# A change to a kernel

A Trainium2 kernel in raw Bass. Each change is traced through the code before it is run; then its result is given, and at the end why.

## The inputs

From the reference program:

~~~python
kernel_name = 'mk_seq_postln_d1_jaxref_r8_fe6ef7'
_drawn_inputs = setup_inputs
def setup_inputs(seed: int=0):
    np.random.seed(seed)
    _w = jnp.asarray
    def _L0_attn_setup():
        import jax, jax.numpy as jnp
        import numpy as np
        D = 128
        H = 16
        DH = D // H
        key = jax.random.key(seed)
        ks = jax.random.split(key, 7)
        s = 0.02
        return {'z': jax.random.normal(ks[0], (8, 128, D), dtype=jnp.float32), 'ln_w': jnp.ones((D,), dtype=jnp.float32), 'ln_b': jnp.zeros((D,), dtype=jnp.float32), 'W_qkv': jax.random.normal(ks[1], (D, 3 * D), dtype=jnp.float32) * s, 'b_qkv': jnp.zeros((3 * D,), dtype=jnp.float32), 'W_proj': jax.random.normal(ks[2], (D, D), dtype=jnp.float32) * s, 'b_proj': jnp.zeros((D,), dtype=jnp.float32)}
    _L0_attn_in = _L0_attn_setup()
    def _L0_ffn_setup():
        import jax, jax.numpy as jnp
        import numpy as np
        D = 128
        N_EXP = 8
        TOP_K = 1
        key = jax.random.key(seed)
        ks = jax.random.split(key, 7)
        s = 0.02
        return {'x': jax.random.normal(ks[0], (4, 256, D), jnp.float32), 'gate_w': jax.random.normal(ks[1], (D, N_EXP), jnp.float32) * s, 'gate_b': jnp.zeros((N_EXP,), jnp.float32), 'w1': jax.random.normal(ks[2], (N_EXP, D, 4 * D), jnp.float32) * s, 'b1': jnp.zeros((N_EXP, 4 * D), jnp.float32), 'w2': jax.random.normal(ks[3], (N_EXP, 4 * D, D), jnp.float32) * s, 'b2': jnp.zeros((N_EXP, D), jnp.float32)}
    _L0_ffn_in = _L0_ffn_setup()
    _d = {'L0_attn_z': _L0_attn_in['z'], 'L0_attn_ln_w': _L0_attn_in['ln_w'], 'L0_attn_ln_b': _L0_attn_in['ln_b'], 'L0_attn_W_qkv': _L0_attn_in['W_qkv'], 'L0_attn_b_qkv': _L0_attn_in['b_qkv'], 'L0_attn_W_proj': _L0_attn_in['W_proj'], 'L0_attn_b_proj': _L0_attn_in['b_proj'], 'L0_ffn_gate_w': _L0_ffn_in['gate_w'], 'L0_ffn_gate_b': _L0_ffn_in['gate_b'], 'L0_ffn_w1': _L0_ffn_in['w1'], 'L0_ffn_b1': _L0_ffn_in['b1'], 'L0_ffn_w2': _L0_ffn_in['w2'], 'L0_ffn_b2': _L0_ffn_in['b2']}
    _x0 = _d['L0_attn_z']
    _d['L0_attn_z'] = jax.random.normal(jax.random.fold_in(jax.random.key(seed), 1), (8, 512, 128), dtype=_x0.dtype)
    del _x0
    return _d
def setup_inputs(seed=0):
    import zlib
    import numpy as np
    out = dict(_drawn_inputs(seed))
    spreads = {'L0_attn_ln_w': (1.0, 0.6),
     'L0_attn_ln_b': (0.0, 0.8),
     'L0_attn_b_qkv': (0.0, 0.665),
     'L0_attn_b_proj': (0.0, 0.1),
     'L0_ffn_gate_b': (0.0, 0.5),
     'L0_ffn_b1': (0.0, 0.8),
     'L0_ffn_b2': (0.0, 0.474)}
    factors = {'L0_attn_W_qkv': 8.0,
     'L0_attn_W_proj': 4.265,
     'L0_ffn_gate_w': 3.063,
     'L0_ffn_w1': 5.991,
     'L0_ffn_w2': 5.461}
    for name, (base, spread) in spreads.items():
        noise = np.random.default_rng([zlib.crc32(name.encode()), seed]).standard_normal(out[name].shape)
        drawn = base * np.exp(spread * noise) if base else spread * noise
        out[name] = jnp.asarray(drawn.astype(out[name].dtype))
    for name, factor in factors.items():
        out[name] = (out[name] * factor).astype(out[name].dtype)
    return out
~~~

## The kernel

This version passes the check below. Parts that the changes do not touch are left out, as marked.

~~~python
import concourse.bass as bass
from concourse import mybir
from contextlib import ExitStack
F32 = mybir.dt.float32
BF16 = mybir.dt.bfloat16
I32 = mybir.dt.int32
U32 = mybir.dt.uint32
ALU = mybir.AluOpType
ACT = mybir.ActivationFunctionType
AX = mybir.AxisListType
P = 128
B, S, D = 8, 512, 128
H, DH = 16, 8
E, FF = 8, 512
QB = S // P
TILES = B * QB
GRP = 4
NG = H // GRP
UNITS = B * NG
PARTS = 3
ROWS = PARTS * PARTS * DH
KROWS = 96
HW = 32
EPS = 1e-5
SCALE = DH ** -0.5
ROW = D + 2
CAP = TILES * P + P
STEP = 4
NT = -(-(TILES + E - 1) // STEP) * STEP
FC = FF // P
PROJECT_AT = {(1, 1): 0, (1, 2): 1, (1, 3): 2, (2, 1): 3}
RESIDUAL_AT = {(1, 2): 0, (1, 3): 1, (2, 0): 2, (2, 2): 3}
FAR = 1 << 20
ROUND = 1.5 * 2.0 ** 23
def build(nc, z, ln_w, ln_b, w_qk, w_v, b_qk, b_v, w_proj, b_proj, gate_w, gate_b, w1, b1, w2, b2, out):
    ctx = ExitStack()
    with ctx:
        def sb(name, shape, dt=F32):
            return ctx.enter_context(nc.sbuf_tensor(name, shape, dt))
        def sem(name):
            return ctx.enter_context(nc.semaphore(name))
        q_parts = nc.dram_tensor("q_parts", (B, PARTS * DH, H, S), BF16).ap()
        k_parts = nc.dram_tensor("k_parts", (B, 5 * DH, H, S), BF16).ap()
        routed = nc.dram_tensor("routed", (E * CAP, ROW), F32).ap()
        ident = sb("ident", [P, P])
# ... lines 46 to 65 left out
        x_sb = sb("x_sb", [P, TILES, D])
        v_all = sb("v_all", [P, TILES, D])
        mv = sb("mv", [P, TILES, 2])
        ve = sb("ve", [P, TILES])
        rstd = sb("rstd", [P, TILES])
        zstats = sb("zstats", [P, TILES, 6])
        zn = sb("zn", [P, 2, QB, D])
# ... lines 73 to 75 left out
        qs = sb("qs", [KROWS, NG, GRP, S], BF16)
        ks = sb("ks", [KROWS, NG, GRP, S], BF16)
        vs = sb("vs", [P, NG, QB, GRP, HW])
        negm = sb("negm", [P, QB, GRP])
        negm_r = sb("negm_r", [P, QB, GRP])
        negm_p = sb("negm_p", [P, QB, PARTS, GRP], BF16)
        mrow = sb("mrow", [PARTS * GRP, S], BF16)
        probs = sb("probs", [P, 2 * GRP, S])
        oT = sb("oT", [P, NG, S])
        rec = sb("rec", [P, H])
        o_sb = sb("o_sb", [P, QB, D])
        oT_sb = sb("oT_sb", [P, P])
        y_sb = sb("y_sb", [P, QB, ROW])
        ystats = sb("ystats", [P, QB, 6])
        ymean, yvar, yrstd = (sb(n, [P, QB]) for n in ("ymean", "yvar", "yrstd"))
        mom = sb("mom", [P, 4, QB])
        x1T = sb("x1T", [P, S])
        logits, shifted, ex, is_top, cand = (sb(n, [P, QB, E]) for n in
                                             ("logits", "shifted", "ex", "is_top", "cand"))
        top, total, found = (sb(n, [P, QB]) for n in ("top", "total", "found"))
        onehot = sb("onehot", [P, QB, E], BF16)
        ranks = sb("ranks", [P, 2, QB, E])
        base = sb("base", [P, QB + 1, E])
        place = sb("place", [P, QB, E])
        slot = sb("slot", [P, QB], U32)
        token = sb("token", [P, QB])
        pad_slot = sb("pad_slot", [P, E], U32)
        numbers = sb("numbers", [P, 2 * E + 1 + 2 * NT], I32)
# ... lines 104 to 108 left out
        after, after_w = sb("after", [1, NT, E - 1]), sb("after_w", [1, NT, E - 1])
# ... lines 110 to 123 left out
        ps = ctx.enter_context(nc.psum_tensor("ps", [P, 8, 512], F32))
        MISC = 7
# ... lines 126 to 136 left out
        sm = {n: sem(n) for n in names}
# ... lines 138 to 145 left out
        LOAD = 16 * 7
        STORE = 16 * 3
        NP = 10
        block = ctx.enter_context(nc.Block())
        def heads(rows_):
            return rows_[:, :].rearrange("p (o n) -> p o n", o=1).to_broadcast([PARTS, GRP, S])
        def moments(eng, st, mean, var, sem_, before):
            sq, dif, dd, both = (mom[:, k, :] for k in range(4))
            eng.tensor_tensor(sq, st[:, :, 2], st[:, :, 5], ALU.add).then_inc(sem_, 1)
            eng.tensor_tensor(dif, st[:, :, 1], st[:, :, 4], ALU.subtract).then_inc(sem_, 1)
            eng.tensor_tensor(both, st[:, :, 1], st[:, :, 4], ALU.add).then_inc(sem_, 1)
            eng.wait_ge(sem_, before + 3)
            eng.tensor_scalar(mean, both, 0.5, None, ALU.mult).then_inc(sem_, 1)
            eng.tensor_tensor(dd, dif, dif, ALU.mult).then_inc(sem_, 1)
            eng.wait_ge(sem_, before + 5)
            eng.tensor_scalar(dd, dd, 0.25, EPS, ALU.mult, ALU.add).then_inc(sem_, 1)
            eng.wait_ge(sem_, before + 6)
            eng.tensor_scalar(sq, sq, 1.0 / D, None, ALU.mult).then_inc(sem_, 1)
            eng.wait_ge(sem_, before + 7)
            eng.tensor_tensor(var, dd, sq, ALU.add).then_inc(sem_, 1)
        MOMENTS = 8
# ... lines 167 to 198 left out
            def mrow_out(v, g):
                sp.wait_ge(sm["mrow_ok"], v + 1)
                for a in range(PARTS):
                    sp.dma_start(qs[ROWS + a:ROWS + a + 1, g, :, :], mrow[GRP * a:GRP * (a + 1), :])\
                      .then_inc(mrow_in[g], 16)
# ... lines 204 to 214 left out
            def slots(b, first, last, later, stored):
                for g in range(NG):
                    s = NG * b + g
                    if not (last and g > 0):
                        if not (first and g == 0):
                            sp.wait_ge(sm["pair_ok"], 2 * QB * s)
                        if g == 1 and first:
                            load(b + 1, 0, lambda: sp.wait_ge(parts_out[1], STORE))
                        elif g == 1:
                            load(b + 1, 0, lambda: sp.wait_ge(parts_out[0], STORE * (b + 1)))
                        else:
                            load(b + (g + 3) // NG, (g + 3) % NG)
                    if not (last and g == NG - 1):
                        mrow_out(s + 1, (g + 1) % NG)
                    if g == 0 and stored:
                        sp.wait_ge(sm["later_lo"], 2 * b)
                        store_parts(b + 1, 0)
# ... lines 232 to 242 left out
            def first_row(i):
                return sp.value_load(table[0:1, 0, bass.ds(i, 1)], min_val=0, max_val=E * CAP - P)
            def load_x(i, k, at):
                sp.dma_start(rows_x[:, k, :], routed[bass.ds(at, P), 0:D]).then_inc(rowsx_in[k], 16)
            def load_rows(i, k, at):
                sp.dma_start(rows[:, k, :], routed[bass.ds(at, P), :]).then_inc(rows_in[k], 16)
# ... lines 249 to 263 left out
        def _(pool):
# ... lines 265 to 274 left out
            def rstd_of(b):
                r = slice(QB * b, QB * (b + 1))
                pool.wait_ge(sm["stat_ok"], b + 1)
                pool.tensor_scalar(ve[:, r], mv[:, r, 1], EPS, None, ALU.add).then_inc(sm["ve_ok"], 1)
                pool.wait_ge(sm["ve_ok"], b + 1)
                pool.tensor_tensor(rstd[:, r], ve[:, r], half[:, :], ALU.pow).then_inc(sm["rstd_ok"], 1)
# ... lines 281 to 296 left out
            pool.memset(pad_row[:, 0:D + 1], 0.0)
            pool.memset(pad_row[:, D + 1:ROW].bitcast(I32), FAR).then_inc(sm["numbers_ok"], 1)
            pool.wait_ge(sm["numbers_ok"], 3)
            pool.tensor_copy(base[:, QB, :], numbers_f[:, 0:E]).then_inc(sm["ranks_copied"], 1)
            pool.tensor_copy(y_sb[:, :, D + 1].bitcast(I32), token[:, :]).then_inc(sm["token_ok"], 1)
            def values(b, g):
                src = v_all[:, bass.ds(QB * b, QB), GRP * DH * g:GRP * DH * (g + 1)]
                pool.tensor_copy(vs[:, g, :, :, 0:DH], src.rearrange("p c (j d) -> p c j d", d=DH))\
                    .then_inc(sm["vs_ok"], 1)
            pool.wait_ge(sm["consts"], 5)
# ... lines 307 to 309 left out
            pool.wait_ge(pr["v_all_ok"][1], 1)
            for b in range(2, B):
                rstd_of(b)
            def twice(a):
                xb = x_sb[:, bass.ds(QB * (a + 2), QB), :]
                pool.wait_ge(sm["later_zn"], a + 1)
                pool.tensor_tensor(xb, xb, xb, ALU.add).then_inc(sm["later_twice"], 1)
                pool.wait_ge(sm["later_twice"], a + 1)
                pool.tensor_tensor(xb, xb, bp_sb[:, :].rearrange("p (o d) -> p o d", o=1)
                                   .to_broadcast([P, QB, D]), ALU.add).then_inc(sm["later_zb"], 1)
            def later_rests(a):
                for side in range(2):
                    pool.wait_ge(sm["later_hi"], 2 * a + side + 1)
                    pool.tensor_tensor(rest[:, 1, side], rest[:, 0, side], parts[:, 0, side, 0],
                                       ALU.subtract).then_inc(sm["later_rest"], 1)
            def later_lows(a):
                for side in range(2):
                    pool.wait_ge(sm["later_mid"], 2 * a + side + 1)
                    pool.tensor_tensor(parts[:, 0, side, 2], rest[:, 1, side], parts[:, 0, side, 1],
                                       ALU.subtract).then_inc(sm["later_lo"], 1)
            def norm_of(ob):
                pool.wait_ge(sm["ystat_ok"], QB * (ob + 1))
                moments(pool, ystats, ymean[:, :], yvar[:, :], sm["mom_link"], MOMENTS * ob)
                pool.wait_ge(sm["mom_link"], MOMENTS * (ob + 1))
                pool.tensor_tensor(yrstd[:, :], yvar[:, :], half[:, :], ALU.pow).then_inc(sm["yrstd_ok"], 1)
            def route(ob, last):
                PL = QB + 7
                def link(op, n):
                    op.then_inc(sm["place_link"], 1)
                    pool.wait_ge(sm["place_link"], PL * ob + n)
                pool.wait_ge(sm["ranks_copied"], ob + 2)
                link(pool.tensor_copy(base[:, 0, :], base[:, QB, :]), 1)
                for t in range(QB):
                    link(pool.tensor_tensor(base[:, t + 1, :], base[:, t, :], ranks[:, 1, t, :], ALU.add), t + 2)
                link(pool.tensor_tensor(place[:, :, :], base[:, 0:QB, :], ranks[:, 0, :, :], ALU.add), QB + 2)
                link(pool.tensor_tensor(place[:, :, :], place[:, :, :], onehot[:, :, :], ALU.mult), QB + 3)
                for n, w in ((4, 4), (5, 2), (6, 1)):
                    link(pool.tensor_tensor(place[:, :, 0:w], place[:, :, 0:w], place[:, :, w:2 * w], ALU.add),
                         QB + n)
                link(pool.tensor_copy(slot[:, :], place[:, :, 0]), QB + 7)
                pool.wait_ge(sm["weight_ok"], ob + 1)
                pool.wait_ge(sm["x1_ok"], ob + 1)
                for t in range(QB):
                    pool.indirect_dma_start(routed[:, :], bass.IndirectOffsetOnAxis(ap=slot[:, t:t + 1], axis=0),
                                            y_sb[:, t, :], None).then_inc(sm["routed_out"], 16)
                if not last:
                    pool.tensor_scalar(token[:, :], token[:, :], float(S), None, ALU.add)\
                        .then_inc(sm["token_link"], 1)
                    pool.wait_ge(sm["routed_out"], 16 * QB * (ob + 1))
                    pool.wait_ge(sm["token_link"], ob + 1)
                    pool.tensor_copy(y_sb[:, :, D + 1].bitcast(I32), token[:, :]).then_inc(sm["token_ok"], 1)
            def slots(b, first, last, later):
                for g in range(NG):
                    if not (first and g == 0) and not (last and g > 0):
                        pool.wait_ge(sm["pv_ok"], QB * (NG * b + g))
                        values(b if g == 0 else b + 1, (g - 1) % NG)
                    if g == 2:
                        if not first:
                            norm_of(b - 1)
                        if later:
                            twice(b)
                    if g == 3:
                        if later:
                            later_rests(b)
                            later_lows(b)
                        if not first:
                            route(b - 1, False)
            for b in range(B):
                slots(b, b == 0, b == B - 1, b < B - 2)
            norm_of(B - 1)
            route(B - 1, True)
            pool.tensor_scalar(pad_slot[:, :], base[:, QB, :], numbers_f[:, 2 * E:2 * E + 1], None, ALU.add)\
                .then_inc(sm["pads_ok"], 1)
            pool.wait_ge(sm["pads_ok"], 1)
# ... lines 384 to 400 left out
        def _(dve):
            V = nc.vector
            def z_stats(b):
                dve.wait_ge(z_in[b], 16)
                for t in range(QB):
                    V.bn_stats(zstats[:, QB * b + t, :], x_sb[:, QB * b + t, :]).then_inc(sm["stat_link"], 1)
                dve.wait_ge(sm["stat_link"], QB * b + QB)
                for t in range(QB):
                    last = V.bn_aggr(mv[:, QB * b + t, :], zstats[:, QB * b + t, :])
                last.then_inc(sm["stat_ok"], 1)
            def zn_of(b, k):
                for t in range(QB):
                    last = V.tensor_scalar(zn[:, k, t, :], x_sb[:, bass.ds(QB * b + t, 1), :]
                                           .rearrange("p o d -> p (o d)"), mv[:, bass.ds(QB * b + t, 1), 0],
                                           rstd[:, bass.ds(QB * b + t, 1)], ALU.subtract, ALU.mult)
                return last
# ... lines 417 to 444 left out
                                       .rearrange("p (o d) -> p o d", o=1).to_broadcast([P, QB, D]),
                                       op0=ALU.mult, op1=ALU.add)
            z_stats(2)
            def maximum(v, j, qb):
                n = GRP * QB * v + QB * j + qb
                if j == 0 and qb == 0 and not (isinstance(v, int) and v == 0):
                    dve.wait_ge(sm["nm_ok"], v)
                dve.wait_ge(sm["max_ok"], n + 1)
                V.tensor_reduce(negm[:, qb, j:j + 1], ps[:, 4 + qb % 2, :], AX.X, ALU.max, negate=True)\
                 .then_inc(sm["max_used"], 1)
            def split_maxima(v):
                dve.wait_ge(sm["max_used"], GRP * QB * (v + 1))
                if not (isinstance(v, int) and v == 0):
                    dve.wait_ge(sm["mT_ok"], v)
                hi, mid, lo = (negm_p[:, :, a, :] for a in range(PARTS))
                V.tensor_copy(hi, negm[:, :, :]).then_inc(sm["nm_link"], 1)
                dve.wait_ge(sm["nm_link"], 3 * v + 1)
                V.tensor_tensor(negm_r[:, :, :], negm[:, :, :], hi, ALU.subtract).then_inc(sm["nm_link"], 1)
                dve.wait_ge(sm["nm_link"], 3 * v + 2)
                V.tensor_copy(mid, negm_r[:, :, :]).then_inc(sm["nm_link"], 1)
                dve.wait_ge(sm["nm_link"], 3 * v + 3)
                V.tensor_tensor(lo, negm_r[:, :, :], mid, ALU.subtract).then_inc(sm["nm_ok"], 1)
            def normalise(ob, qb):
                dve.wait_ge(sm["tr_ok"], QB * ob + qb + 1)
                o = ps[:, MISC, :].rearrange("p (h c) -> p h c", c=HW)
                if qb > 0:
                    dve.wait_ge(sm["norm_ok"], QB * ob + qb)
                V.reciprocal(rec[:, :], o[:, :, DH]).then_inc(sm["rec_ok"], 1)
                dve.wait_ge(sm["rec_ok"], QB * ob + qb + 1)
                V.tensor_tensor(o_sb[:, qb, :].rearrange("p (h d) -> p h d", d=DH), o[:, :, 0:DH],
                                rec[:, :].rearrange("p (h o) -> p h o", o=1).to_broadcast([P, H, DH]),
                                ALU.mult).then_inc(sm["norm_ok"], 1)
            def residual(ob, qb):
                t = QB * ob + qb
                dve.wait_ge(sm["proj_ok"], t + 1)
                V.tensor_tensor(y_sb[:, qb, 0:D], ps[:, MISC, P:2 * P], x_sb[:, bass.ds(t, 1), :]
                                .rearrange("p o d -> p (o d)"), ALU.add).then_inc(sm["y_ok"], 1)
                dve.wait_ge(sm["y_ok"], t + 1)
                V.bn_stats(ystats[:, qb, :], y_sb[:, qb, 0:D]).then_inc(sm["ystat_ok"], 1)
            def x1_of(ob):
                dve.wait_ge(sm["yrstd_ok"], ob + 1)
                for t in range(QB):
                    last = V.tensor_scalar(y_sb[:, t, 0:D], y_sb[:, t, 0:D], ymean[:, t:t + 1],
                                           yrstd[:, t:t + 1], ALU.subtract, ALU.mult)
                last.then_inc(sm["x1_ok"], 1)
            def over_tiles(a):
                return a.rearrange("p (o e) -> p o e", o=1).to_broadcast([P, QB, E])
            def over_experts(a):
                return a[:, :].rearrange("p (t o) -> p t o", o=1).to_broadcast([P, QB, E])
            rev = numbers_f[:, E:2 * E]
            def gate(ob, step):
                n = ob + 1
                if step == 0:
                    dve.wait_ge(sm["logits_ok"], n)
                    V.tensor_tensor(logits[:, :, :], ps[:, MISC, 0:QB * E].rearrange("p (t e) -> p t e", e=E),
                                    over_tiles(gb_sb[:, :]), ALU.add).then_inc(sm["lg_ok"], 1)
                if step == 1:
                    dve.wait_ge(sm["lg_ok"], n)
                    V.tensor_reduce(top[:, :], logits[:, :, :], AX.X, ALU.max).then_inc(sm["top_ok"], 1)
                if step == 2:
                    dve.wait_ge(sm["top_ok"], n)
                    V.tensor_tensor(shifted[:, :, :], logits[:, :, :], over_experts(top), ALU.subtract)\
                     .then_inc(sm["shifted_ok"], 1)
                    V.tensor_tensor(is_top[:, :, :], logits[:, :, :], over_experts(top), ALU.is_equal)\
                     .then_inc(sm["is_top_ok"], 1)
                if step == 3:
                    dve.wait_ge(sm["is_top_ok"], n)
                    V.tensor_tensor(cand[:, :, :], is_top[:, :, :], over_tiles(rev), ALU.mult)\
                     .then_inc(sm["cand_ok"], 1)
                if step == 4:
                    dve.wait_ge(sm["cand_ok"], n)
                    V.tensor_reduce(found[:, :], cand[:, :, :], AX.X, ALU.max).then_inc(sm["found_ok"], 1)
                if step == 5:
                    dve.wait_ge(sm["found_ok"], n)
                    V.tensor_tensor(onehot[:, :, :], cand[:, :, :], over_experts(found), ALU.is_equal)\
                     .then_inc(sm["onehot_ok"], 1)
            def weight(ob):
                dve.wait_ge(sm["ex_ok"], ob + 1)
                V.tensor_reduce(total[:, :], ex[:, :, :], AX.X, ALU.add).then_inc(sm["total_ok"], 1)
                dve.wait_ge(sm["ranks_ok"], ob + 1)
                V.tensor_copy(ranks[:, :, :, :], ps[:, MISC, 0:2 * QB * E]
                              .rearrange("p (k t e) -> p k t e", k=2, e=E)).then_inc(sm["ranks_copied"], 1)
                dve.wait_ge(sm["total_ok"], ob + 1)
                V.reciprocal(y_sb[:, :, D], total[:, :]).then_inc(sm["weight_ok"], 1)
            def slots(b, first, last, later):
                for g in range(NG):
                    s = NG * b + g
                    more = not (last and g >= 2)
                    for kc in range(QB):
                        for qb in range(QB):
                            if more:
                                maximum(s + 2, kc, qb)
                            if not first and qb == 1 and (g, kc) in RESIDUAL_AT:
                                if RESIDUAL_AT[g, kc] == 0:
                                    dve.wait_ge(sm["token_ok"], b)
                                    dve.wait_ge(sm["later_zb"], b if not last else b - 1)
                                residual(b - 1, RESIDUAL_AT[g, kc])
                            if not first and qb == 2 and g == 0 and kc > 0:
                                if kc == 1:
                                    dve.wait_ge(sm["max_used"], GRP * QB * (s + 2) + QB * kc + qb + 1)
                                normalise(b - 1, kc - 1)
                            if not first and g == 3 and kc >= 2:
                                gate(b - 1, QB * (kc - 2) + qb)
                        if not first and (g, kc) == (2, 3):
                            x1_of(b - 1)
                        if not first and (g, kc) == (0, 3):
                            normalise(b - 1, QB - 1)
                        if later and (g, kc) == (2, 0):
                            dve.wait_ge(sm["rstd_ok"], B)
                            if not first:
                                dve.wait_ge(sm["later_zT"], b)
                            zn_of(b + 2, 0).then_inc(sm["later_zn"], 1)
                    if more:
                        split_maxima(s + 2)
                    if not first and g == 3:
                        weight(b - 1)
            for v in range(2):
                for j in range(GRP):
                    for qb in range(QB):
                        maximum(v, j, qb)
                    if (v, j) == (1, 0):
                        for b in range(3, B):
                            z_stats(b)
                split_maxima(v)
            slots(0, True, False, True)
            with dve.Fori(1, B - 2) as b:
                slots(b, False, False, True)
            slots(B - 2, False, False, False)
            slots(B - 1, False, True, False)
            ob = B - 1
            for qb in range(QB):
                normalise(ob, qb)
            dve.wait_ge(sm["token_ok"], B)
            for qb in range(QB):
                residual(ob, qb)
            x1_of(ob)
            for step in range(6):
                gate(ob, step)
            weight(ob)
            links = [0]
            def link(op):
                links[0] += 1
                op.then_inc(sm["route_link"], 1)
                dve.wait_ge(sm["route_link"], links[0])
# ... lines 589 to 667 left out
        def _(act):
            A = nc.scalar
# ... lines 670 to 687 left out
            def exps(s, kc, jp):
                n = 2 * QB * s + 2 * kc + jp
                act.wait_ge(sm["pair_ok"], n + 1)
                if not (isinstance(s, int) and s == 0 and kc < 2):
                    act.wait_ge(sm["pv_ok"], QB * s + kc - 1)
                k = GRP * (kc % 2) + 2 * jp
                A.activation(probs[:, k:k + 2, :], ps[:, 2 * jp:2 * jp + 2, :], ACT.Exp, scale=SCALE)\
                 .then_inc(sm["exp_ok"], 1)
            def copy_pv(s, g, b=None):
                act.wait_ge(sm["pv_ok"], QB * (s + 1))
                if g == 0 and b is not None:
                    act.wait_ge(sm["tr_ok"], QB * b)
                A.activation(oT[:, g, :], ps[:, 6, :], ACT.Copy).then_inc(sm["pv_copied"], 1)
            def copy_mrow(v):
                act.wait_ge(sm["mT_ok"], v + 1)
                A.activation(mrow[:, :], ps[0:PARTS * GRP, MISC, :], ACT.Copy).then_inc(sm["mrow_ok"], 1)
            def copy_oT(ob, qb):
                act.wait_ge(sm["oT_ok"], QB * ob + qb + 1)
                A.activation(oT_sb[:, :], ps[:, MISC, 0:P], ACT.Copy).then_inc(sm["oT_copied"], 1)
            def copy_x1T(ob):
                act.wait_ge(sm["x1T_ok"], ob + 1)
                A.activation(x1T[:, :], ps[:, MISC, :], ACT.Copy).then_inc(sm["x1T_copied"], 1)
            def gate_exp(ob):
                act.wait_ge(sm["shifted_ok"], ob + 1)
                A.activation(ex[:, :, :], shifted[:, :, :], ACT.Exp).then_inc(sm["ex_ok"], 1)
            def later_znT(a):
                act.wait_ge(sm["later_zT"], a + 1)
                A.activation(znT[:, 0, :], ps[:, MISC, :], ACT.Identity, bias=ln_bc[:, 0:1],
                             scale=ln_wc[:, 0:1]).then_inc(sm["later_znT"], 1)
# ... lines 717 to 722 left out
            def later_his(a):
                act.wait_ge(parts_out[0], STORE * (a + 1))
                for side in range(2):
                    act.wait_ge(sm["later_qk_copied"], 2 * a + side + 1)
                    A.activation(parts[:, 0, side, 0], rest[:, 0, side], ACT.Copy).then_inc(sm["later_hi"], 1)
            def later_mids(a):
                for side in range(2):
                    act.wait_ge(sm["later_rest"], 2 * a + side + 1)
                    A.activation(parts[:, 0, side, 1], rest[:, 1, side], ACT.Copy).then_inc(sm["later_mid"], 1)
            def later_values(a):
                act.wait_ge(sm["later_v"], a + 1)
                A.activation(v_all[:, bass.ds(QB * (a + 2), QB), :].rearrange("p c d -> p (c d)"),
                             ps[:, MISC, :], ACT.Copy).then_inc(pr["v_all_ok"][0], 1)
            def slots(b, first, last, later):
                for g in range(NG):
                    s = NG * b + g
                    for kc in range(QB):
                        exps(s, kc, 0)
                        if kc == 1 and not (last and g == NG - 1):
                            act.wait_ge(mrow_in[g], 48 * (b + 1))
                            copy_mrow(s + 1)
                        exps(s, kc, 1)
                        if kc == 0 and not (first and g == 0):
                            copy_pv(s - 1, (g - 1) % NG, None if first else b)
                        if not first:
                            if (g, kc) in PROJECT_AT:
                                copy_oT(b - 1, PROJECT_AT[g, kc])
                            if (g, kc) == (3, 1):
                                copy_x1T(b - 1)
                            if (g, kc) == (3, 3):
                                gate_exp(b - 1)
                        if later:
                            if (g, kc) == (2, 2):
                                later_znT(b)
                            if (g, kc) == (2, 3):
                                later_copy(b, 0, first)
                            if (g, kc) == (3, 0):
                                later_copy(b, 1, first)
                            if (g, kc) == (3, 1):
                                later_his(b)
                            if (g, kc) == (3, 2):
                                later_values(b)
                            if (g, kc) == (3, 3):
                                later_mids(b)
# ... lines 767 to 777 left out
            def copy_xT(i, k):
                act.wait_ge(sm["xT_ok"], i + 1)
                if not (isinstance(i, int) and i < 2):
                    act.wait_ge(sm["mm1_ok"], i - 1)
                A.activation(xT[:, k % 2, :], ps[:, 0, 0:P], ACT.Copy).then_inc(sm["xTc_ok"], 1)
# ... lines 783 to 808 left out
        def _(pe):
            T = nc.tensor
# ... lines 811 to 880 left out
            def project(ob, qb):
                pe.wait_ge(sm["oT_copied"], QB * ob + qb + 1)
                T.matmul(ps[:, MISC, P:2 * P], oT_sb[:, :], wp_sb[:, :], start=True, stop=True)\
                 .then_inc(sm["proj_ok"], 1)
            def x1_transposes(ob):
                pe.wait_ge(sm["x1_ok"], ob + 1)
                for t in range(QB):
                    last = T.transpose(ps[:, MISC, P * t:P * (t + 1)], y_sb[:, t, 0:D], ident[:, :])
                last.then_inc(sm["x1T_ok"], 1)
            def gate_logits(ob):
                pe.wait_ge(sm["x1T_copied"], ob + 1)
                for t in range(QB):
                    last = T.matmul(ps[:, MISC, E * t:E * (t + 1)], x1T[:, P * t:P * (t + 1)], gw_sb[:, :],
                                    start=True, stop=True)
                last.then_inc(sm["logits_ok"], 1)
# ... lines 896 to 952 left out
            def after_pv(b, g, kc, first, last, later):
                s = NG * b + g
                if kc == 0 and not (last and g == NG - 1):
                    if not (first and g == 0):
                        pe.wait_ge(sm["mrow_ok"], s + 1)
                    if not first and g == 0:
                        pe.wait_ge(sm["ranks_copied"], b)
                    if not first and g == 2:
                        pe.wait_ge(sm["y_ok"], QB * (b - 1) + 3)
                    if not first and g == 3 and not later:
                        pe.wait_ge(sm["y_ok"], QB * b)
                    if later and g == 3:
                        pe.wait_ge(sm["later_qk_copied"], 2 * b + 2)
# ... lines 966 to 979 left out
            def slots(b, first, last, later):
                for g in range(NG):
                    s = NG * b + g
                    pe.wait_ge(mrow_in[g], 48 * (b + 1))
                    more = not (last and g >= 2)
                    if more:
                        pe.wait_ge(loaded[(g + 2) % NG], LOAD * (b + (g + 2) // NG + 1))
                    def ahead(kc, qb):
                        if more:
                            maximum_scores(s + 2, (g + 2) % NG, kc, qb)
                    for kc in range(QB):
                        ahead(kc, 0)
                        scores(s, g, kc, 0)
                        scores(s, g, kc, 1)
                        ahead(kc, 1)
                        scores(s, g, kc, 2)
                        scores(s, g, kc, 3)
                        ahead(kc, 2)
                        before_pv(b, g, kc, first, last, later)
                        if kc > 0:
                            pv(s, g, kc - 1)
                        elif not (first and g == 0):
                            pv(s - 1, (g - 1) % NG, QB - 1)
                        ahead(kc, 3)
                        after_pv(b, g, kc, first, last, later)
# ... lines 1005 to 1029 left out
            def expert_of(i):
                return pe.value_load(table[0:1, 1, bass.ds(i, 1)], min_val=0, max_val=E - 1)
# ... lines 1032 to 1080 left out
_INS = ["z", "ln_w", "ln_b", "w_qk", "w_v", "b_qk", "b_v", "w_proj", "b_proj", "gate_w", "gate_b",
        "w1", "b1", "w2", "b2"]
def kernel(**inputs):
# ... lines 1084 to 1086 left out
    def given(name):
        return np.asarray(inputs[name])
# ... lines 1089 to 1102 left out
    args = [nc.dram_tensor(n, arrays[n].shape, mybir.dt.from_np(arrays[n].dtype), kind="ExternalInput").ap()
            for n in _INS]
    out = nc.dram_tensor("out", (B * S, D), F32, kind="ExternalOutput").ap()
# ... lines 1106 to 1109 left out
~~~

## The check

Each version is built for the chip and then run in the instruction-level simulator with its race detector on. The run must end, and the outputs must be finite and agree with the reference within bounds. A version can fail by a data race, a semaphore race, a deadlock, NaN or inf, wrong values, a read of memory that it has not written, or a refusal by the build. The simulator fills memory that was never written with NaN and refuses most reads of bytes that still belong to an earlier tile.

## Change 1, to the kernel above

~~~diff
--- before.py
+++ after.py
@@ -76,7 +76,7 @@
         qs = sb("qs", [KROWS, NG, GRP, S], BF16)
         ks = sb("ks", [KROWS, NG, GRP, S], BF16)
         vs = sb("vs", [P, NG, QB, GRP, HW])
-        negm = sb("negm", [P, QB, GRP])
+        negm = sb("negm", [P, 2, QB, GRP])
         negm_r = sb("negm_r", [P, QB, GRP])
         negm_p = sb("negm_p", [P, QB, PARTS, GRP], BF16)
         mrow = sb("mrow", [PARTS * GRP, S], BF16)
@@ -86,6 +86,7 @@
         o_sb = sb("o_sb", [P, QB, D])
         oT_sb = sb("oT_sb", [P, P])
         y_sb = sb("y_sb", [P, QB, ROW])
+        y_last = zn[:, :, :, :].rearrange("p k t d -> p (k t d)")[:, 0:QB * ROW].rearrange("p (t r) -> p t r", r=ROW)
         ystats = sb("ystats", [P, QB, 6])
         ymean, yvar, yrstd = (sb(n, [P, QB]) for n in ("ymean", "yvar", "yrstd"))
         mom = sb("mom", [P, 4, QB])
@@ -147,6 +148,8 @@
         STORE = 16 * 3
         NP = 10
         block = ctx.enter_context(nc.Block())
+        def rows_of(ob):
+            return y_last if isinstance(ob, int) and ob == B - 1 else y_sb
         def heads(rows_):
             return rows_[:, :].rearrange("p (o n) -> p o n", o=1).to_broadcast([PARTS, GRP, S])
         def moments(eng, st, mean, var, sem_, before):
@@ -300,7 +303,7 @@
             pool.tensor_copy(base[:, QB, :], numbers_f[:, 0:E]).then_inc(sm["ranks_copied"], 1)
             pool.tensor_copy(y_sb[:, :, D + 1].bitcast(I32), token[:, :]).then_inc(sm["token_ok"], 1)
             def values(b, g):
-                src = v_all[:, bass.ds(QB * b, QB), GRP * DH * g:GRP * DH * (g + 1)]
+                src = v_all[:, QB * b:QB * (b + 1), GRP * DH * g:GRP * DH * (g + 1)]
                 pool.tensor_copy(vs[:, g, :, :, 0:DH], src.rearrange("p c (j d) -> p c j d", d=DH))\
                     .then_inc(sm["vs_ok"], 1)
             pool.wait_ge(sm["consts"], 5)
@@ -310,8 +313,16 @@
             pool.wait_ge(pr["v_all_ok"][1], 1)
             for b in range(2, B):
                 rstd_of(b)
+            def later_zn(a):
+                if a > 0:
+                    pool.wait_ge(sm["later_zT"], a)
+                for t in range(QB):
+                    n = QB * (a + 2) + t
+                    last = pool.tensor_scalar(zn[:, 0, t, :], x_sb[:, n, :], mv[:, n, 0:1], rstd[:, n:n + 1],
+                                              ALU.subtract, ALU.mult)
+                last.then_inc(sm["later_zn"], 1)
             def twice(a):
-                xb = x_sb[:, bass.ds(QB * (a + 2), QB), :]
+                xb = x_sb[:, QB * (a + 2):QB * (a + 3), :]
                 pool.wait_ge(sm["later_zn"], a + 1)
                 pool.tensor_tensor(xb, xb, xb, ALU.add).then_inc(sm["later_twice"], 1)
                 pool.wait_ge(sm["later_twice"], a + 1)
@@ -327,12 +338,32 @@
                     pool.wait_ge(sm["later_mid"], 2 * a + side + 1)
                     pool.tensor_tensor(parts[:, 0, side, 2], rest[:, 1, side], parts[:, 0, side, 1],
                                        ALU.subtract).then_inc(sm["later_lo"], 1)
+            def x1_of(ob):
+                y = rows_of(ob)
+                pool.wait_ge(sm["yrstd_ok"], ob + 1)
+                for t in range(QB):
+                    last = pool.tensor_scalar(y[:, t, 0:D], y[:, t, 0:D], ymean[:, t:t + 1],
+                                              yrstd[:, t:t + 1], ALU.subtract, ALU.mult)
+                last.then_inc(sm["x1_ok"], 1)
+            def split_maxima(v):
+                m = negm[:, v % 2]
+                pool.wait_ge(sm["max_used"], GRP * QB * (v + 1))
+                if v > 0:
+                    pool.wait_ge(sm["mT_ok"], v)
+                hi, mid, lo = (negm_p[:, :, a, :] for a in range(PARTS))
+                pool.tensor_copy(hi, m).then_inc(sm["nm_link"], 1)
+                pool.wait_ge(sm["nm_link"], 3 * v + 1)
+                pool.tensor_tensor(negm_r[:, :, :], m, hi, ALU.subtract).then_inc(sm["nm_link"], 1)
+                pool.wait_ge(sm["nm_link"], 3 * v + 2)
+                pool.tensor_copy(mid, negm_r[:, :, :]).then_inc(sm["nm_link"], 1)
+                pool.wait_ge(sm["nm_link"], 3 * v + 3)
+                pool.tensor_tensor(lo, negm_r[:, :, :], mid, ALU.subtract).then_inc(sm["nm_ok"], 1)
             def norm_of(ob):
                 pool.wait_ge(sm["ystat_ok"], QB * (ob + 1))
                 moments(pool, ystats, ymean[:, :], yvar[:, :], sm["mom_link"], MOMENTS * ob)
                 pool.wait_ge(sm["mom_link"], MOMENTS * (ob + 1))
                 pool.tensor_tensor(yrstd[:, :], yvar[:, :], half[:, :], ALU.pow).then_inc(sm["yrstd_ok"], 1)
-            def route(ob, last):
+            def route(ob):
                 PL = QB + 7
                 def link(op, n):
                     op.then_inc(sm["place_link"], 1)
@@ -351,33 +382,43 @@
                 pool.wait_ge(sm["x1_ok"], ob + 1)
                 for t in range(QB):
                     pool.indirect_dma_start(routed[:, :], bass.IndirectOffsetOnAxis(ap=slot[:, t:t + 1], axis=0),
-                                            y_sb[:, t, :], None).then_inc(sm["routed_out"], 16)
-                if not last:
-                    pool.tensor_scalar(token[:, :], token[:, :], float(S), None, ALU.add)\
-                        .then_inc(sm["token_link"], 1)
-                    pool.wait_ge(sm["routed_out"], 16 * QB * (ob + 1))
-                    pool.wait_ge(sm["token_link"], ob + 1)
-                    pool.tensor_copy(y_sb[:, :, D + 1].bitcast(I32), token[:, :]).then_inc(sm["token_ok"], 1)
+                                            rows_of(ob)[:, t, :], None).then_inc(sm["routed_out"], 16)
+            def next_numbers(nb):
+                pool.tensor_scalar(token[:, :], token[:, :], float(S), None, ALU.add)\
+                    .then_inc(sm["token_link"], 1)
+                if nb < B - 1:
+                    pool.wait_ge(sm["routed_out"], 16 * QB * nb)
+                pool.wait_ge(sm["token_link"], nb)
+                pool.tensor_copy(rows_of(nb)[:, :, D + 1].bitcast(I32), token[:, :]).then_inc(sm["token_ok"], 1)
             def slots(b, first, last, later):
                 for g in range(NG):
+                    if not (last and g == NG - 1):
+                        split_maxima(NG * b + g + 1)
                     if not (first and g == 0) and not (last and g > 0):
                         pool.wait_ge(sm["pv_ok"], QB * (NG * b + g))
                         values(b if g == 0 else b + 1, (g - 1) % NG)
+                    if g == 0 and b > 1:
+                        route(b - 2)
+                        next_numbers(b - 1)
+                    if g == 1 and later:
+                        later_zn(b)
                     if g == 2:
                         if not first:
                             norm_of(b - 1)
+                            x1_of(b - 1)
                         if later:
                             twice(b)
-                    if g == 3:
-                        if later:
-                            later_rests(b)
-                            later_lows(b)
-                        if not first:
-                            route(b - 1, False)
+                    if g == 3 and later:
+                        later_rests(b)
+                        later_lows(b)
+            split_maxima(0)
             for b in range(B):
                 slots(b, b == 0, b == B - 1, b < B - 2)
+            next_numbers(B - 1)
+            route(B - 2)
             norm_of(B - 1)
-            route(B - 1, True)
+            x1_of(B - 1)
+            route(B - 1)
             pool.tensor_scalar(pad_slot[:, :], base[:, QB, :], numbers_f[:, 2 * E:2 * E + 1], None, ALU.add)\
                 .then_inc(sm["pads_ok"], 1)
             pool.wait_ge(sm["pads_ok"], 1)
@@ -445,48 +486,33 @@
                                        .rearrange("p (o d) -> p o d", o=1).to_broadcast([P, QB, D]),
                                        op0=ALU.mult, op1=ALU.add)
             z_stats(2)
-            def maximum(v, j, qb):
+            def maximum(v, par, j, qb):
                 n = GRP * QB * v + QB * j + qb
-                if j == 0 and qb == 0 and not (isinstance(v, int) and v == 0):
-                    dve.wait_ge(sm["nm_ok"], v)
+                if j == 0 and qb == 0 and not (isinstance(v, int) and v < 2):
+                    dve.wait_ge(sm["nm_ok"], v - 1)
                 dve.wait_ge(sm["max_ok"], n + 1)
-                V.tensor_reduce(negm[:, qb, j:j + 1], ps[:, 4 + qb % 2, :], AX.X, ALU.max, negate=True)\
+                V.tensor_reduce(negm[:, par, qb, j:j + 1], ps[:, 4 + qb % 2, :], AX.X, ALU.max, negate=True)\
                  .then_inc(sm["max_used"], 1)
-            def split_maxima(v):
-                dve.wait_ge(sm["max_used"], GRP * QB * (v + 1))
-                if not (isinstance(v, int) and v == 0):
-                    dve.wait_ge(sm["mT_ok"], v)
-                hi, mid, lo = (negm_p[:, :, a, :] for a in range(PARTS))
-                V.tensor_copy(hi, negm[:, :, :]).then_inc(sm["nm_link"], 1)
-                dve.wait_ge(sm["nm_link"], 3 * v + 1)
-                V.tensor_tensor(negm_r[:, :, :], negm[:, :, :], hi, ALU.subtract).then_inc(sm["nm_link"], 1)
-                dve.wait_ge(sm["nm_link"], 3 * v + 2)
-                V.tensor_copy(mid, negm_r[:, :, :]).then_inc(sm["nm_link"], 1)
-                dve.wait_ge(sm["nm_link"], 3 * v + 3)
-                V.tensor_tensor(lo, negm_r[:, :, :], mid, ALU.subtract).then_inc(sm["nm_ok"], 1)
-            def normalise(ob, qb):
+            by_head = ps[:, MISC, :].rearrange("p (h c) -> p h c", c=HW)
+            def row_sums(ob, qb):
                 dve.wait_ge(sm["tr_ok"], QB * ob + qb + 1)
-                o = ps[:, MISC, :].rearrange("p (h c) -> p h c", c=HW)
                 if qb > 0:
                     dve.wait_ge(sm["norm_ok"], QB * ob + qb)
-                V.reciprocal(rec[:, :], o[:, :, DH]).then_inc(sm["rec_ok"], 1)
+                V.reciprocal(rec[:, :], by_head[:, :, DH]).then_inc(sm["rec_ok"], 1)
+            def normalise(ob, qb):
+                o = by_head
                 dve.wait_ge(sm["rec_ok"], QB * ob + qb + 1)
                 V.tensor_tensor(o_sb[:, qb, :].rearrange("p (h d) -> p h d", d=DH), o[:, :, 0:DH],
                                 rec[:, :].rearrange("p (h o) -> p h o", o=1).to_broadcast([P, H, DH]),
                                 ALU.mult).then_inc(sm["norm_ok"], 1)
-            def residual(ob, qb):
+            def residual(ob, qb, y):
                 t = QB * ob + qb
                 dve.wait_ge(sm["proj_ok"], t + 1)
-                V.tensor_tensor(y_sb[:, qb, 0:D], ps[:, MISC, P:2 * P], x_sb[:, bass.ds(t, 1), :]
+                V.tensor_tensor(y[:, qb, 0:D], ps[:, MISC, P:2 * P], x_sb[:, bass.ds(t, 1), :]
                                 .rearrange("p o d -> p (o d)"), ALU.add).then_inc(sm["y_ok"], 1)
-                dve.wait_ge(sm["y_ok"], t + 1)
-                V.bn_stats(ystats[:, qb, :], y_sb[:, qb, 0:D]).then_inc(sm["ystat_ok"], 1)
-            def x1_of(ob):
-                dve.wait_ge(sm["yrstd_ok"], ob + 1)
-                for t in range(QB):
-                    last = V.tensor_scalar(y_sb[:, t, 0:D], y_sb[:, t, 0:D], ymean[:, t:t + 1],
-                                           yrstd[:, t:t + 1], ALU.subtract, ALU.mult)
-                last.then_inc(sm["x1_ok"], 1)
+            def y_stats(ob, qb, y):
+                dve.wait_ge(sm["y_ok"], QB * ob + qb + 1)
+                V.bn_stats(ystats[:, qb, :], y[:, qb, 0:D]).then_inc(sm["ystat_ok"], 1)
             def over_tiles(a):
                 return a.rearrange("p (o e) -> p o e", o=1).to_broadcast([P, QB, E])
             def over_experts(a):
@@ -518,14 +544,14 @@
                     dve.wait_ge(sm["found_ok"], n)
                     V.tensor_tensor(onehot[:, :, :], cand[:, :, :], over_experts(found), ALU.is_equal)\
                      .then_inc(sm["onehot_ok"], 1)
-            def weight(ob):
+            def weight(ob, y):
                 dve.wait_ge(sm["ex_ok"], ob + 1)
                 V.tensor_reduce(total[:, :], ex[:, :, :], AX.X, ALU.add).then_inc(sm["total_ok"], 1)
                 dve.wait_ge(sm["ranks_ok"], ob + 1)
                 V.tensor_copy(ranks[:, :, :, :], ps[:, MISC, 0:2 * QB * E]
                               .rearrange("p (k t e) -> p k t e", k=2, e=E)).then_inc(sm["ranks_copied"], 1)
                 dve.wait_ge(sm["total_ok"], ob + 1)
-                V.reciprocal(y_sb[:, :, D], total[:, :]).then_inc(sm["weight_ok"], 1)
+                V.reciprocal(y[:, :, D], total[:, :]).then_inc(sm["weight_ok"], 1)
             def slots(b, first, last, later):
                 for g in range(NG):
                     s = NG * b + g
@@ -533,39 +559,38 @@
                     for kc in range(QB):
                         for qb in range(QB):
                             if more:
-                                maximum(s + 2, kc, qb)
-                            if not first and qb == 1 and (g, kc) in RESIDUAL_AT:
-                                if RESIDUAL_AT[g, kc] == 0:
-                                    dve.wait_ge(sm["token_ok"], b)
-                                    dve.wait_ge(sm["later_zb"], b if not last else b - 1)
-                                residual(b - 1, RESIDUAL_AT[g, kc])
-                            if not first and qb == 2 and g == 0 and kc > 0:
-                                if kc == 1:
-                                    dve.wait_ge(sm["max_used"], GRP * QB * (s + 2) + QB * kc + qb + 1)
-                                normalise(b - 1, kc - 1)
-                            if not first and g == 3 and kc >= 2:
+                                maximum(s + 2, g % 2, kc, qb)
+                            if first:
+                                continue
+                            if qb == 0 and (g, kc) in RESIDUAL_AT:
+                                y_stats(b - 1, RESIDUAL_AT[g, kc], y_sb)
+                            if g == 0 and kc > 0:
+                                if qb == 2:
+                                    if kc == 1:
+                                        dve.wait_ge(sm["max_used"], GRP * QB * (s + 2) + QB * kc + qb + 1)
+                                    row_sums(b - 1, kc - 1)
+                                if qb == 3:
+                                    normalise(b - 1, kc - 1)
+                            if (g, kc, qb) == (1, 0, 0):
+                                row_sums(b - 1, QB - 1)
+                            if (g, kc, qb) == (1, 0, 1):
+                                normalise(b - 1, QB - 1)
+                            if g == 3 and kc >= 2:
                                 gate(b - 1, QB * (kc - 2) + qb)
-                        if not first and (g, kc) == (2, 3):
-                            x1_of(b - 1)
-                        if not first and (g, kc) == (0, 3):
-                            normalise(b - 1, QB - 1)
-                        if later and (g, kc) == (2, 0):
-                            dve.wait_ge(sm["rstd_ok"], B)
-                            if not first:
-                                dve.wait_ge(sm["later_zT"], b)
-                            zn_of(b + 2, 0).then_inc(sm["later_zn"], 1)
-                    if more:
-                        split_maxima(s + 2)
+                        if not first and (g, kc) in PROJECT_AT:
+                            if PROJECT_AT[g, kc] == 0:
+                                dve.wait_ge(sm["token_ok"], b)
+                                dve.wait_ge(sm["later_zb"], b if not last else b - 1)
+                            residual(b - 1, PROJECT_AT[g, kc], y_sb)
                     if not first and g == 3:
-                        weight(b - 1)
+                        weight(b - 1, y_sb)
             for v in range(2):
                 for j in range(GRP):
                     for qb in range(QB):
-                        maximum(v, j, qb)
+                        maximum(v, v, j, qb)
                     if (v, j) == (1, 0):
                         for b in range(3, B):
                             z_stats(b)
-                split_maxima(v)
             slots(0, True, False, True)
             with dve.Fori(1, B - 2) as b:
                 slots(b, False, False, True)
@@ -573,14 +598,14 @@
             slots(B - 1, False, True, False)
             ob = B - 1
             for qb in range(QB):
+                row_sums(ob, qb)
                 normalise(ob, qb)
-            dve.wait_ge(sm["token_ok"], B)
             for qb in range(QB):
-                residual(ob, qb)
-            x1_of(ob)
+                residual(ob, qb, y_last)
+                y_stats(ob, qb, y_last)
             for step in range(6):
                 gate(ob, step)
-            weight(ob)
+            weight(ob, y_last)
             links = [0]
             def link(op):
                 links[0] += 1
@@ -737,10 +762,10 @@
                 for g in range(NG):
                     s = NG * b + g
                     for kc in range(QB):
-                        exps(s, kc, 0)
                         if kc == 1 and not (last and g == NG - 1):
                             act.wait_ge(mrow_in[g], 48 * (b + 1))
                             copy_mrow(s + 1)
+                        exps(s, kc, 0)
                         exps(s, kc, 1)
                         if kc == 0 and not (first and g == 0):
                             copy_pv(s - 1, (g - 1) % NG, None if first else b)
@@ -883,9 +908,10 @@
                 T.matmul(ps[:, MISC, P:2 * P], oT_sb[:, :], wp_sb[:, :], start=True, stop=True)\
                  .then_inc(sm["proj_ok"], 1)
             def x1_transposes(ob):
+                y = rows_of(ob)
                 pe.wait_ge(sm["x1_ok"], ob + 1)
                 for t in range(QB):
-                    last = T.transpose(ps[:, MISC, P * t:P * (t + 1)], y_sb[:, t, 0:D], ident[:, :])
+                    last = T.transpose(ps[:, MISC, P * t:P * (t + 1)], y[:, t, 0:D], ident[:, :])
                 last.then_inc(sm["x1T_ok"], 1)
             def gate_logits(ob):
                 pe.wait_ge(sm["x1T_copied"], ob + 1)
~~~

### Trace

1. The hunks, in order.
- `negm` gets a parity axis.
- `y_last` is a view of `zn`, and `rows_of` selects it for ob 7.
- `values` and `twice` use static slices.
- Pool gains `later_zn`, `x1_of` and `split_maxima`. `route` is split from `next_numbers` and runs one batch later.
- DVE loses the splits, `zn_of` for later batches and `x1_of`. `normalise` is split into `row_sums` and `normalise`, and `residual` into `residual` and `y_stats`; most of their calls in the slots are moved.
- The DVE tail drops `wait_ge(token_ok, B)`.
- ACT puts `copy_mrow` before `exps(s, 1, 0)`.
- PE `x1_transposes` reads `rows_of(ob)`.

2. `negm` parity. `maximum(s + 2, g % 2, ...)` has v = 4b+g+2, so v % 2 = g % 2, matching `negm[:, v % 2]`. Maximum v waits for `nm_ok` v-1, which means splits 0..v-2 are done. Split v waits for `max_used` 16(v+1), all 16 maxima of v. For v = 2 the wait is 1, for v = 17 it is 16, and for v = 31 it is 30. Pool splits 0 first, then 4b+g+1, ending at 31. The links 3v+1..3v+3 agree, and `mT_ok` v protects `negm_p`. The buffer hand-over closes.

3. Can Pool block a split that PE needs? At slot b, g=2, Pool does split 4b+3 and then `norm_of(b-1)`, which needs `ystat_ok` 4b. The last `y_stats` is at DVE (2,2,0), after residual 3 at (2,1). PE needs split 4b+4 only at (3,0). At g=3, `later_lows` needs ACT's mids at (3,3), while split 4b+5 is needed in the next slot. At g=0, `route(b-2)` needs results of slot b-1. No printed cycle appears.

4. Token and row reuse. `token_ok` is 1 from the prologue. Slot 1 waits for 1. In slot 2, `route(0)` brings `routed_out` to 64, `next_numbers(1)` waits for 64, and `token_ok` becomes 2, which residual(1,0) needs. In slot 7, `route(5)` gives 384, `next_numbers(6)` waits for 384, and `token_ok` becomes 7. The same wait precedes gate and weight of slot b, so `onehot` and `ranks` are not overwritten under `route(b-2)`. In the tail, gate(7) needs logits that follow `x1_of(7)`, which comes after `route(6)` on Pool.

5. `y_last`. It takes 4·130 = 520 of the 1024 floats of `zn`: all of half 0 and 8 floats of half 1. The last later use is batch 7 through `later_zn(5)`. Its transposes precede znT, the qk copies, `later_hi` and Pool's `later_rests(5)`, so Pool's write at `next_numbers(7)` is ordered. DVE residual(7) comes after PE work of slot 7, hence after those reads too. Token column 129, weight column 128 and columns 0:128 do not overlap. Every route reader sees the name its writer used: 7 uses `y_last`, and 6 and below, the loop value included, use `y_sb`.

6. `slot` in the last two routes. `route(6)` issues DMAs reading `slot`. `route(7)` rewrites it with `tensor_copy(slot[:, :], place[:, :, 0])`, and no printed `routed_out` wait stands between, since `next_numbers(7)` skips its wait and runs earlier. The Trainium skill's DMA page says GpSimd cores generate these descriptors. Pool's linked `norm_of(7)` instructions intervene and complete on all cores, so the cores have generated the descriptors by then. Whether the detector counts offsets as read until DMA completion is not shown. This stays a secondary risk.

7. `later_zn` reads `rstd` written by Pool itself with no `rstd_ok` wait. Splits 0..2 come between and wait on `nm_link` values raised by later Pool instructions, so the earlier pow results are complete. `mv` was covered by `stat_ok` waits on Pool. `twice` still waits for `later_zn`. `zn` half 0 for a=0 is written after split 2, hence after PE maxima that follow the prologue's transposes. Operands are SBUF, legal for Pool.

8. `x1_of` on Pool. It waits for `yrstd_ok`. The rows were read by `bn_stats` before `ystat_ok`. `route` waits for `x1_ok`. `ystats` is rewritten by DVE only after the previous gate, which follows `x1_ok`. This holds in the tail also.

9. ACT order. `copy_mrow(s+1)` needs `mT_ok` s+2 from PE's kc=0 work. At g=3 with `later`, that work waits for `later_qk_copied` 2b+2, which ACT raises at (3,0), before this point. At g=2 it waits for `y_ok` 4(b-1)+3; the third residual is now at (1,3), earlier than before. No cycle.

10. The MISC bank around (1,0). DVE used to run `normalise(b-1, 3)` at the end of (0,3), before `split_maxima(4b+2)` of the same stream. PE writes the `mrow` transposes of v = 4b+2 into MISC at (1,0), since `copy_mrow` reads `ps[0:12, MISC, :]`. In the old code `nm_ok` 4b+3 therefore implied that DVE had finished reading the row sums and outputs in MISC.

11. Does that still hold? Split 4b+2 now belongs to Pool and waits for `max_used` 16(4b+3), which the last maximum of g=0 raises, and for `mT_ok` 4b+2. For b=1: v=6, `max_used` 112. At g=1 DVE then does maximum(7,1,0,0), `row_sums(0,3)`, maximum(7,1,0,1), `normalise(0,3)`. `nm_ok` 7 can arrive before both MISC reads.

12. Another order for those reads? PE's score for qb=3 reuses bank 5 of qb=1, and its `max_used` wait would cover `row_sums(0,3)` at most. `normalise(0,3)` comes after maximum(7,1,0,1), so that wait does not include it. The printed kc=0 waits of `after_pv` are `mrow_ok`, `ranks_copied` for g=0, `y_ok` for g=2 and late g=3, and `later_qk_copied`; none for g=1 names `norm_ok`. `mrow_ok` 4b+2 is a previous copy.

13. The rest of `after_pv`, and `before_pv`, `maxima_to_rows`, `to_tokens` and `to_channels`, are left out. A `norm_ok` 4b wait could stand at (1,0) in those lines. One point leans that way: the printed `y_ok` QB*b for g=3 was already implied by `nm_ok` in slot 6, so the author does write some redundant waits. The PSUM page says a TensorE write and a VectorE read of one bank and quadrant together are a collision; rows 0..11 share quadrant 0 with the DVE read.

14. Weighing. Most moved work closes on printed waits. The removed implication at (1,0) has no printed replacement, and it would be met first, in slot b=1. The offset reuse in the last route comes second. The forecast is a data race on MISC, with real uncertainty because the deciding PE lines are unseen.

Verdict before the run: it fails with a data race (chance of passing: 45 in 100).

### Result

The version failed with a data race.

~~~text
PsumBankConflict: PSUM bank conflict (core 0): PE WRITE(ps) and the earlier DVE READ(ps) both use PSUM bank 7, partitions 0-31, and nothing orders them: the earlier instruction is DVE instruction #208 and engine PE is only synchronized with DVE instructions through #207.
Prior Instruction I-2317 : DVE TensorTensor wait:S[rec_ok]>=R[DVE_tmp_2307] out=[dt.float32@o_sb_set+384:[[512, 128], [1, 128]]] in=[dt.float32@ps_set+3584:[[4096, 128], [32, 16], [1, 8]], dt.float32@rec_set:[[16, 128], [1, 16], [0, 8]]] op=AluOpType.mult  update:S[norm_ok]++1
Current Instruction I-5129 :  PE Matmult wait:S[nm_ok]>=R[PE_tmp_5092] out=[dt.float32@ps_set+3584:[[4096, 12], [1, 128]]] in=[dt.bfloat16@ident_b_set:[[128, 128], [1, 128]], dt.bfloat16@negm_p_set:[[48, 128], [1, 12]]] start_tensor_calc=True stop_tensor_calc=True tile_size=(128, 32) tile_position=(0, 0) 
~~~

## Trying a fix

Steps 10 to 12: DVE #208 is `normalise(b-1, 3)` (`o_sb_set+384`), reading bank 7; PE writes it at (1,0), synchronized only through #207. PE needs `norm_ok` 4b there. Step 6's rewrite of `slot` likewise lost its `routed_out` wait, so it gets one for 448.

~~~diff
--- before.py
+++ after.py
@@ -419,4 +419,5 @@
             norm_of(B - 1)
             x1_of(B - 1)
+            pool.wait_ge(sm["routed_out"], 16 * QB * (B - 1))
             route(B - 1)
             pool.tensor_scalar(pad_slot[:, :], base[:, QB, :], numbers_f[:, 2 * E:2 * E + 1], None, ALU.add)\
@@ -984,4 +985,6 @@
                     if not first and g == 0:
                         pe.wait_ge(sm["ranks_copied"], b)
+                    if not first and g == 1:
+                        pe.wait_ge(sm["norm_ok"], QB * b)
                     if not first and g == 2:
                         pe.wait_ge(sm["y_ok"], QB * (b - 1) + 3)
~~~

`norm_ok` reaches 4(b-1)+4 = 4b with the last `normalise`, which needs only maxima PE issues before `after_pv`, so no printed cycle arises. At g=2 `y_ok` and at g=0 `ranks_copied` already cover the DVE reads. The `routed_out` wait counts seven finished batches and cannot block. What remains is the later branch at g=3, where the order after residual 3 likely rests on a left-out `y_ok` wait. Chance of passing: 80 in 100.

The patched version passed the check.

The pass confirms that `norm_ok` 4b closes the reported conflict without a deadlock; the patched version was not run on a chip. The patch cures the fault, holding PE at (1, 0) until the last `normalise`. The `routed_out` wait was not tested alone and gives up overlap of the tail's place arithmetic with `route(6)`'s DMAs; just before the `slot` copy would do. "needs only maxima" is false: `row_sums` also waits for `tr_ok`, and the PE lines that raise it are left out, so the absence of a deadlock rests on the run. The g=3 `y_ok` wait is a guess.

## Why change 1 failed

In the kernel before the change, DVE ran the last `normalise` of a batch before its own `split_maxima(s + 2)`, so that split's `nm_ok` implied a finished read. The change gave the split to Pool, where it waits for `max_used` and not for `norm_ok`, and moved the last `normalise` to (1, 0), so `nm_ok` no longer implies that read. The Trainium skill's PSUM page gives the rule: a TensorE write and a VectorE read of one bank and quadrant must be ordered. An overlap raises `PSUM_COLLISION` and mostly gives the reader wrong data, so results on a chip can be wrong.

The trace in hindsight. The forecast was right, and steps 10 to 12 decided it. Steps 12 and 13 rested on left-out PE lines; the message shows that no wait there covered the last `normalise`. Step 6's second doubt, `slot` rewritten by `route(7)` behind the DMAs of `route(6)`, was not reached by the failing run. Its closing on generated descriptors was inference. The patched version waits for `routed_out` 448 first, so no run shows whether the detector would have reported it.

To carry over. When a step moves from one engine to another, list what its semaphore implied by program order on the old engine, such as finished reads of a shared PSUM bank, and find a wait for each item.
